# A change to a kernel

A Trainium2 kernel in raw Bass. Each change is traced through the code before it is run; then its result is given, and at the end why.

## The inputs

From the reference program:

~~~python
kernel_name = 'mk_flamingo_gated_d1_seqx_r8_4a3276'
~~~

The reference program's inputs, by name, type and shape:

~~~text
x: float32 [8, 128, 256]
ctx_2048: float32 [8, 128, 256]
g_xattn: float32 [1]
g_ffn: float32 [1]
L0_xattn_wq: float32 [256, 256]
L0_xattn_bq: float32 [256]
L0_xattn_wkv: float32 [512, 256]
L0_xattn_bkv: float32 [512]
L0_xattn_wp: float32 [256, 256]
L0_xattn_bp: float32 [256]
L0_ffn_gate_weight: float32 [64, 256]
L0_ffn_Wg: float32 [64, 176, 256]
L0_ffn_Wu: float32 [64, 176, 256]
L0_ffn_Wd: float32 [64, 256, 176]
L0_ffn_Sg: float32 [352, 256]
L0_ffn_Su: float32 [352, 256]
L0_ffn_Sd: float32 [256, 352]
~~~

## The kernel

This version passes the check below. Parts that the changes do not touch are left out, as marked.

~~~python
import concourse.bass as bass
from concourse import mybir
from contextlib import ExitStack
import numpy as np
P = 128
TILES, TOK, D = 8, 128, 256
T = TILES * TOK
HALF = T // 2
KC = D // P
HEADS, DH = 16, 16
VW = 32
ROWG = 4
HPC = HEADS // KC
EXPERTS, GROUPS, TOPG, TOPK = 64, 8, 3, 6
GSIZE = EXPERTS // GROUPS
# ... lines 16 to 24 stand in the diff
SPARE = T
LASTROW = T + CAP
ROWS = T + 2 * P
LOGIT_BANK = (7, 6)
SD_BANK = (4, 5, 6, 3)
SD_ORDER = (1, 0, 3, 2)
NORM2 = ((0, 4), (4, 7), (7, 8))
H_BANK = (0, 1, 4, 5)
V_BANK = (4, 6, 7, 4)
# ... lines 34 to 43 stand in the diff
MARK, CHOSEN = 1.0, 2.0
SCALE = 1.0 / float(np.sqrt(DH))
def gated_block(nc, a, out):
    f32, bf16, u32 = mybir.dt.float32, mybir.dt.bfloat16, mybir.dt.uint32
    ALU, ACT, AX = mybir.AluOpType, mybir.ActivationFunctionType, mybir.AxisListType
    ctx = ExitStack()
    with ctx:
        def sb(name, shape, dt=f32):
            return ctx.enter_context(nc.sbuf_tensor(name, shape, dt))
        def sem(name):
            return ctx.enter_context(nc.semaphore(name))
# ... lines 55 to 61 stand in the diff
                at[0] += n
                return arena[0:parts, at[0] - n:at[0]]
            return cut
        stream = sb("stream", [P, 20 * T])
        cut = carver(stream)
        cut(20 * T - 10 * T)
        kEO = cut(KC * TILES * 2 * TOK).rearrange("p (c b j t) -> p c b j t", c=KC, b=TILES, j=2)
# ... lines 69 to 78 stand in the diff
        w_rows, w_fix = [cut(4 * D).rearrange("p (c h) -> p c h", c=4) for _ in range(2)]
        wkv = cut(KC * 2 * D).rearrange("p (k h) -> p k h", k=KC)
        vpad = cut(TILES * HEADS * VW).rearrange("p (b h e) -> p b h e", b=TILES, h=HEADS)
        headsT = [cut(4 * TOK) for _ in range(2)]
        cut = carver(scratch)
        sact = cut(3 * T)
        sgate = [cut(512) for _ in range(2)]
        key, key2 = [cut(HALF) for _ in range(2)]
        lists = cut(2 * EXPERTS, CAP)
        first, once = [cut(CAP, CAP) for _ in range(2)]
        slots = cut(EXPERTS, CAP)
        cut(T - 3 * EXPERTS - 2 * CAP)
        overT = cut(T, EXPERTS)
        logit, pexp, over = [cut(TILES * EXPERTS).rearrange("p (b e) -> p b e", b=TILES) for _ in range(3)]
        eout = cut(TILES * (EXPERTS + 8 - TOPK)).rearrange("p (b e) -> p b e", b=TILES)
        sup = [cut(512) for _ in range(2)]
# ... lines 95 to 107 stand in the diff
        wqT = sb("wqT", [P, KC, D])
        wpT = sb("wpT", [P, KC, D], bf16)
        bqk = sb("bqk", [P, 4])
        bvp = sb("bvp", [P, 2, D])
# ... lines 112 to 119 left out
        ident = sb("ident", [P, P])
        identb = sb("identb", [P, P], bf16)
        before = sb("before", [P, P])
# ... lines 123 to 125 left out
        slotc = sb("slotc", [P, 2 + EXPERTS + 2])
        parity = slotc[:, 2 + EXPERTS:]
        tokv = xn[:, 0:4].rearrange("p b h -> p (b h)").rearrange("p (i t) -> p i t", i=2)
        zeros = sb("zeros", [P, 2 * ROW])
# ... lines 130 to 162 left out
        last = sb("last", [P, 4])
        order = sb("order", [2 * EXPERTS, CAP])
        reverse = sb("reverse", [CAP, CAP])
        slotv = sb("slotv", [CAP, 2, EXPERTS])
        empty = sb("empty", [CAP, EXPERTS])
        gidx = sb("gidx", [CAP, EXPERTS], u32)
# ... lines 169 to 186 stand in the diff
        pool_set, dve_chain, act_chain, pool_chain = sem("pool_set"), sem("dve_chain"), sem("act_chain"), sem("pool_chain")
        tanh_done, tbp_done, xp_done = sem("tanh_done"), sem("tbp_done"), sem("xp_done")
        consts_b = sem("consts_b")
        mv_done, bn_done, bn2_done, veps_done, rstd_done, nmr_done, xn_done = [
            sem(n) for n in ("mv_done", "bn_done", "bn2_done", "veps_done", "rstd_done", "nmr_done", "xn_done")]
        xq_done, xqT_psum, xqT_done = sem("xq_done"), sem("xqT_psum"), sem("xqT_done")
        w_done, w_psum, wT_done = sem("w_done"), sem("w_psum"), sem("wT_done")
        unit_psum, unit_done, odd_done, kbias_done = [sem(n) for n in ("unit_psum", "unit_done", "odd_done", "kbias_done")]
        v_psum, v_done = sem("v_psum"), sem("v_done")
        vpad_zero, headsT_done, heads_psum = sem("vpad_zero"), sem("headsT_done"), sem("heads_psum")
        s_psum, max_done, split_done, nm_psum, nm_done, st_psum, exp_done, pv_psum, norm_done, oq_done, att_chain, ors_done, round_done = [
            sem(n) for n in ("s_psum", "max_done", "split_done", "nm_psum", "nm_done", "st_psum", "exp_done",
                             "pv_psum", "norm_done", "oq_done", "att_chain", "ors_done", "round_done")]
        oT_psum, oT_done, y_psum, y1_done, x2_done = [
            sem(n) for n in ("oT_psum", "oT_done", "y_psum", "y1_done", "x2_done")]
        h_done, hT_psum, hT_done, logit_psum, shift_done, pexp_done = [
            sem(n) for n in ("h_done", "hT_psum", "hT_done", "logit_psum", "shift_done", "pexp_done")]
        wrow_done, sel_done, selT_psum, key_done, pos_psum, over_done, overT_psum, overT_done = [
            sem(n) for n in ("wrow_done", "sel_done", "selT_psum", "key_done", "pos_psum", "over_done",
                             "overT_psum", "overT_done")]
        selS_done, key_made = sem("selS_done"), sem("key_made")
        slotc_done, lists_done, lists_psum = sem("slotc_done"), sem("lists_done"), sem("lists_psum")
        order_done, slot_psum, idx_done = sem("order_done"), sem("slot_psum"), sem("idx_done")
# ... lines 210 to 220 stand in the diff
        @block.sync
        def _(sp):
            sp.dma_start(x[:, 0:4], a["x"][:, 0:4]).then_inc(got_x, 16)
            sp.dma_start(x[:, 4:8], a["x"][:, 4:8]).then_inc(got_x2, 16)
            sp.dma_start(w_rows[:, 0:2], a["w_rows"][:, 0:2]).then_inc(got_w, 16)
            sp.dma_start(wkv[:, :, 0:D], a["wkv"][:, :, 0:D]).then_inc(got_kv, 16)
            sp.dma_start(ctxT[:, :, 0:512], a["ctxT"][:, :, 0:512]).then_inc(got_ctx, 16)
            sp.dma_start(ctxT[:, :, 512:T], a["ctxT"][:, :, 512:T]).then_inc(got_ctx2, 16)
            sp.dma_start(w_rows[:, 2:4], a["w_rows"][:, 2:4]).then_inc(got_w2, 16)
            sp.dma_start(wkv[:, :, D:2 * D], a["wkv"][:, :, D:2 * D]).then_inc(got_w2, 16)
            sp.dma_start(gateT[:], a["gateT"]).then_inc(got_gate, 16)
            sp.dma_start(reverse[:], a["reverse"]).then_inc(got_reverse, 16)
            sp.wait_ge(pool_set, 1)
            sp.dma_start(table[T:ROWS].rearrange("(p a) h -> p (a h)", p=P), zeros[:]).then_inc(table_out, 16)
# ... lines 235 to 269 stand in the diff
                sp.dma_start(out[2 * j:2 * j + 2].rearrange("b p h -> p b h"), xn[:, 2 * j:2 * j + 2]).then_inc(stored, 16)
            sp.wait_ge(stored, 64)
        @block.gpsimd
        def _(pool):
            g = nc.gpsimd
            g.memset(zeros[:], 0.0).then_inc(pool_set, 1)
# ... lines 276 to 291 left out
            g.tensor_copy(identb[:], ident[:]).then_inc(consts_b, 1)
            g.tensor_copy(beforeb[:], before[:]).then_inc(consts_b, 1)
            pool.wait_ge(tbp_done, 1)
            for b in range(TILES):
                pool.wait_ge(xn_done, b + 1)
                g.tensor_tensor(x[:, b], x[:, b], bvp[:, 1], ALU.add).then_inc(xp_done, 1)
            def residual(m):
                pool.wait_ge(y1_done, m + 1)
                g.tensor_tensor(x[:, m], xq[:, m], x[:, m], ALU.add).then_inc(x2_done, 1)
            def heads_to_int(b):
                pool.wait_ge(ors_done, b + 1)
                g.tensor_scalar(xn[:, b], xq[:, b], ors[:, b:b + 1], ROUND, ALU.mult, ALU.add).then_inc(round_done, 1)
                pool.wait_ge(round_done, b + 1)
                g.tensor_scalar(oq[:, b], xn[:, b], ROUND, None, ALU.subtract).then_inc(oq_done, 1)
            def norm2_rstd(i):
                n = slice(*NORM2[i])
# ... lines 308 to 310 left out
            for b in range(1, TILES):
                if b >= 3:
                    residual(b - 3)
                if b == TILES - 1:
# ... lines 315 to 323 stand in the diff
            norm2_rstd(1)
            residual(TILES - 1)
            norm2_rstd(2)
            def shared_hidden(u):
# ... lines 328 to 331 left out
                g.tensor_tensor(sact[0:n, c * T + 512 * h:c * T + 512 * h + 512], sgate[u % 2][0:n], sup[u % 2][0:n], ALU.mult).then_inc(sact_done, 1)
            for u in range(3):
                shared_hidden(u)
            for i, t in enumerate((first, once)):
                g.tensor_tensor(t, ident[0:CAP, 0:CAP], slotc[0:CAP, i:i + 1].broadcast_to([CAP, CAP]), ALU.mult).then_inc(slotc_done, 1)
            pool.wait_ge(got_tokv, 16)
            pool.wait_ge(selS_done, 1)
# ... lines 339 to 371 stand in the diff
            act.dma_start(bqk[:], a["bqk"]).then_inc(got_small, 16)
            act.dma_start(gates[:], a["gates"].broadcast_to([P, 2])).then_inc(got_small, 16)
            for i, t in enumerate((ident, before)):
                act.dma_start(t[:], a["consts"][:, P * i:P * i + P]).then_inc(got_const, 16)
# ... lines 376 to 382 stand in the diff
                if what == "q":
                    s.activation(qT[:, c, 512 * half:512 * half + 512], bank[u % UNIT_BUF], ACT.Identity, bias=bqk[:, c:c + 1]).then_inc(unit_done, 1)
                else:
                    s.activation(kEO[:, c, 4 * half:4 * half + 4, 0], bank[u % UNIT_BUF].rearrange("p (b t) -> p b t", b=4), ACT.Identity,
                                 bias=kbias[:, c, 0:1], scale=parity[:, 0:1]).then_inc(unit_done, 1)
            def normalise(b):
                s.activation(xn[:, b], x[:, b], ACT.Identity, bias=nmr[:, b:b + 1], scale=rstd[:, b:b + 1]).then_inc(xn_done, 1)
            def xq_across(j):
                act.wait_ge(xqT_psum, j + 1)
                s.activation(xqT[:, :, 256 * j:256 * j + 256], bank[6 + j % 2][:].rearrange("p (k t) -> p k t", k=KC), ACT.Copy).then_inc(xqT_done, 1)
# ... lines 393 to 403 left out
            s.activation(wqT[:].rearrange("p k (c o) -> p c k o", c=2), bank[4].rearrange("p (c k o) -> p c k o", c=2, k=KC), ACT.Copy).then_inc(wT_done, 1)
# ... lines 405 to 414 left out
            s.activation(wpT[:].rearrange("p k (c o) -> p c k o", c=2), bank[5][:, 0:256].bitcast(bf16).rearrange("p (c k o) -> p c k o", c=2, k=KC), ACT.Copy).then_inc(wT_done, 1)
            def negmax_across(b):
# ... lines 417 to 419 left out
                s.activation(negmaxT[b % 2][:], bank[7][:, 256:256 + TOK // 2].bitcast(bf16), ACT.Copy).then_inc(nm_done, 1)
            def heads_out(b):
# ... lines 422 to 424 left out
                s.activation(headsT[b % 2], bank[6], ACT.Copy).then_inc(headsT_done, 1)
            def heads_row(m):
                act.wait_ge(oT_psum, m + 1)
                s.activation(oT[m % 2][:], bank[6][:, 0:TOK].bitcast(bf16).rearrange("p (k t) -> p k t", k=KC), ACT.Copy).then_inc(oT_done, 1)
            def second_norm(b):
                s.activation(rows[:, b, 0:D], x[:, b], ACT.Identity, bias=nmr[:, b:b + 1], scale=rstd[:, b:b + 1]).then_inc(h_done, 1)
            def h_across(j):
                act.wait_ge(hT_psum, j + 1)
                s.activation(hT[:, :, 256 * j:256 * j + 256], bank[H_BANK[j]][:].rearrange("p (k t) -> p k t", k=KC), ACT.Copy).then_inc(hT_done, 1)
            def silu_gate(u):
# ... lines 435 to 438 left out
                s.activation(sgate[u % 2][0:n], bank[2 * (u % 2)][0:n], ACT.Silu).then_inc(sgate_done, 1)
                s.activation(sup[u % 2][0:n], bank[2 * (u % 2) + 1][0:n], ACT.Copy).then_inc(sup_done, 1)
            def exponential(b, i):
# ... lines 442 to 444 left out
                s.activation(probs[b % 2].rearrange("p (c r t) -> p r c t", c=KC, r=ROWG)[:, 2 * i:2 * i + 2],
                             psum[:, ST_BANK + 2 * i:ST_BANK + 2 * i + 2].rearrange("p r (c t) -> p r c t", c=KC),
                             ACT.Exp, scale=SCALE).then_inc(exp_done, 1)
# ... lines 448 to 468 left out
            def exponentials(half):
                act.wait_ge(shift_done, half + 1)
# ... lines 471 to 485 left out
            s.activation(key2, bank[4][:, 0:HALF // 2].bitcast(bf16), ACT.Copy).then_inc(selS_done, 1)
            silu_gate(2)
            silu_gate(3)
            silu_gate(4)
            for j in range(2):
# ... lines 491 to 517 stand in the diff
                ins.then_inc(dve_chain, 1)
                dve.wait_ge(dve_chain, chain[0])
            def odd_out(u):
                what, c, half = units[u]
                dve.wait_ge(unit_done, u + 1)
                v.tensor_scalar(kEO[:, c, 4 * half:4 * half + 4, 1], bank[u % UNIT_BUF].rearrange("p (b t) -> p b t", b=4),
                                parity[:, 1:2], kbias[:, c, 1:2], ALU.mult, ALU.add).then_inc(odd_done, 1)
            def stats(b, done):
                v.bn_stats(stat[:, b], x[:, b]).then_inc(done, 1)
            def norm_scalars(done, base, meanwhile=lambda: None):
# ... lines 528 to 531 left out
                v.tensor_scalar(veps[:], mv[:, :, 1], EPS, None, ALU.add).then_inc(veps_done, 1)
                meanwhile()
                dve.wait_ge(rstd_done, base)
                v.scalar_tensor_tensor(out=nmr[:], in0=mv[:, :, 0], scalar=-1.0, in1=rstd[:], op0=ALU.mult, op1=ALU.mult).then_inc(nmr_done, 1)
# ... lines 536 to 542 left out
            def wq_fixed():
                dve.wait_ge(got_w, 16)
                fix_weights(0)
                for i in range(2):
                    v.tensor_scalar(w_rows[:, i], w_fix[:, i], ROUND, wsc[:, i:i + 1], ALU.subtract, ALU.mult).then_inc(w_done, 1)
# ... lines 548 to 556 left out
            def quantise(half):
                for b in range(4 * half, 4 * half + 4):
                    i = v.tensor_scalar(xn[:, b], xn[:, b], qrs[:, b:b + 1], ROUND, ALU.mult, ALU.add)
                    if b % 2:
                        link(i)
                        for n in (b - 1, b):
                            v.tensor_scalar(xq[:, n], xn[:, n], ROUND, qsc[:, n:n + 1], ALU.subtract, ALU.mult).then_inc(xq_done, 1)
# ... lines 564 to 570 left out
            def values_of(j):
                dve.wait_ge(v_psum, j + 1)
                for b in (2 * j, 2 * j + 1):
                    v.tensor_tensor(vpad[:, b, :, 0:DH], bank[V_BANK[j]][:, D * (b % 2):D * (b % 2) + D].rearrange("p (h d) -> p h d", h=HEADS),
                                    bvp[:, 0].rearrange("p (h d) -> p h d", h=HEADS), ALU.add).then_inc(v_done, 1)
            dve.wait_ge(got_small, 64)
            dve.wait_ge(got_const, 48)
            v.tensor_tensor(kbias[:], bqk[:, 2:4].unsqueeze(2).broadcast_to([P, KC, 2]), parity.unsqueeze(1).broadcast_to([P, KC, 2]), ALU.mult).then_inc(kbias_done, 1)
            v.tensor_reduce(pick[:], ident[:].rearrange("p (i h) -> p h i", h=HEADS), AX.X, ALU.max).then_inc(consts_b, 1)
# ... lines 580 to 587 left out
            v.tensor_scalar(bvp[:, 1], bvp[:, 1], tg[:, 0:1], None, ALU.mult).then_inc(tbp_done, 1)
# ... lines 589 to 593 left out
            for i in range(2):
                v.tensor_scalar(wp_int[:, i], w_fix[:, 2 + i], ROUND, None, ALU.subtract).then_inc(w_done, 1)
                v.tensor_scalar(wdiag[:, i], ident[:], wsc[:, 2 + i:3 + i], None, ALU.mult).then_inc(w_done, 1)
# ... lines 597 to 603 left out
            def split_max(b):
# ... lines 605 to 607 left out
                v.tensor_scalar(negmax[:, u, :, 0:HEADS], four_times, -1.0, None, ALU.mult).then_inc(split_done, 1)
                dve.wait_ge(split_done, 2 * b + 1)
                v.scalar_tensor_tensor(out=negmax[:, u, :, HEADS:2 * HEADS], in0=four_times, scalar=-1.0, in1=negmax[:, u, :, 0:HEADS],
                                       op0=ALU.mult, op1=ALU.subtract).then_inc(split_done, 1)
# ... lines 612 to 614 left out
            def heads_normalised(b, u):
# ... lines 616 to 618 left out
                v.tensor_tensor(xq_flat[:, bass.ds(b * D, D)].rearrange("p (h d) -> p h d", h=HEADS), heads_out[:, :, 0:DH],
                                rden[:, u].unsqueeze(2).broadcast_to([P, HEADS, DH]), ALU.mult).then_inc(norm_done, 1)
            def heads_scale(b):
                one = bass.ds(b, 1)
                dve.wait_ge(norm_done, b + 1)
                v.tensor_reduce(oamax[:, one], xq_flat[:, bass.ds(b * D, D)], AX.X, ALU.max, apply_absolute_value=True).then_inc(att_chain, 1)
# ... lines 625 to 685 left out
            def weights(half):
                n = four(half)
                dve.wait_ge(pexp_done, 4 * half + 4)
# ... lines 689 to 691 left out
                v.scalar_tensor_tensor(out=rows[:, n, D:ROW], in0=eout[:, n, 0:EXPERTS], scalar=CHOSEN, in1=pexp[:, n],
                                       op0=ALU.is_equal, op1=ALU.mult).then_inc(wrow_done, 1)
# ... lines 694 to 717 left out
            v.tensor_scalar(wscale[:], bank[5][:, 256:512], tg[:, 0:1], None, ALU.mult).then_inc(wT_done, 1)
# ... lines 719 to 728 left out
            v.tensor_scalar(xn[:, b], xq[:, b], ors[:, b:b + 1], ROUND, ALU.mult, ALU.add).then_inc(round_done, 1)
            dve.wait_ge(round_done, b + 1)
            v.tensor_scalar(oq[:, b], xn[:, b], ROUND, None, ALU.subtract).then_inc(oq_done, 1)
# ... lines 732 to 754 left out
            v.tensor_tensor(key, bank[4][:, 0:HALF // 2].bitcast(bf16), tokv[:, 0], ALU.mult).then_inc(key_made, 1)
# ... lines 756 to 760 left out
            def add_shared(j):
                dve.wait_ge(sd_psum, SD_ORDER.index(j) + 1)
                for b in (2 * j, 2 * j + 1):
                    v.scalar_tensor_tensor(out=x[:, b], in0=bank[SD_BANK[j]][:, D * (b % 2):D * (b % 2) + D], scalar=tg[:, 1:2],
                                           in1=x[:, b], op0=ALU.mult, op1=ALU.add).then_inc(base_done, 1)
# ... lines 766 to 768 left out
            v.scalar_tensor_tensor(out=over, in0=pos_bank, scalar=CAP - 1.0, in1=rows[:, :, D:ROW], op0=ALU.is_ge, op1=ALU.mult).then_inc(over_done, 1)
            for r in range(1, CAP // 8):
                round_(r)
                if r == 4:
                    dve.wait_ge(key_done, 1)
                    link(v.tensor_reduce(last[:, 0:1], key2, AX.X, ALU.max))
                    link(v.tensor_scalar(last[:, 1:2], last[:, 0:1], -1.0, T + 1.0, ALU.mult, ALU.add))
                    link(v.scalar_tensor_tensor(out=last[:, 2:3], in0=last[:, 0:1], scalar=0.0, in1=last[:, 1:2], op0=ALU.is_gt, op1=ALU.mult))
# ... lines 777 to 779 left out
            dve.wait_ge(slot_psum, 1)
            choice, other = [bank[7][0:CAP, 256 + EXPERTS * i:256 + EXPERTS * (i + 1)] for i in range(2)]
            link(v.tensor_copy(slots, choice))
# ... lines 783 to 837 stand in the diff
                    pe.wait_ge(unit_done, u - UNIT_BUF + 1)
                    pe.wait_ge(odd_done, min(u - UNIT_BUF + 1, 2))
                for k in range(KC):
# ... lines 841 to 990 left out
            def logits(j):
                pe.wait_ge(hT_done, j + 1)
                half = j // 2
# ... lines 994 to 1034 left out
            for b in range(TILES):
                half = b // 4
# ... lines 1037 to 1067 left out
            t.transpose(bank[7][0:CAP, 0:2 * EXPERTS], order[:], ident[:]).then_inc(lists_psum, 1)
# ... lines 1069 to 1072 left out
            for i, (w, src, w_last, src_last) in enumerate(((first, of_first, once, of_second), (reverse[:], of_second, once, of_first))):
                dst = bank[7][0:CAP, 256 + EXPERTS * i:256 + EXPERTS * (i + 1)]
                t.matmul(dst, w, src, start=True, stop=False)
                last = t.matmul(dst, w_last, src_last, start=False, stop=True)
            last.then_inc(slot_psum, 1)
# ... lines 1078 to 1119 stand in the diff
    notlast = np.where(slot == CAP - 1, 0.0, 1.0)
    spare = np.repeat(slot[:, None].astype(np.float64), EXPERTS, 1)
    spare[CAP - 1] = CAP + np.arange(EXPERTS)
    odd = (slot // DH % 2).astype(np.float64)
    c = np.concatenate([np.eye(P), np.triu(np.ones((P, P)), 1), notlast[:, None], 1 - notlast[:, None], spare, 1 - odd[:, None], odd[:, None]], 1)
    tok = np.arange(T).reshape(2, 1, HALF)
    tokv = np.repeat(np.stack([T - tok, tok + 1], 2), EXPERTS, 1).reshape(P, 2, HALF)
    reverse = np.zeros((CAP, CAP))
    reverse[:CAP - 1, :CAP - 1] = np.eye(CAP - 1)[::-1]
    return c.astype(np.float32), tokv.astype(np.float32), reverse.astype(np.float32)
def kernel(**inputs):
    import concourse.bacc as _bacc
    from concourse.bass_utils import run_bass_kernel_spmd as _run
    g = {k: np.asarray(v) for k, v in inputs.items()}
    n = lambda k: g["L0_" + k]
    lay = np.ascontiguousarray
# ... lines 1136 to 1143 stand in the diff
        "wkv": chunks(n("xattn_wkv").T),
        "w_rows": lay(np.concatenate([n("xattn_wq").reshape(2, P, D), n("xattn_wp").reshape(2, P, D)]).transpose(1, 0, 2)),
        "bqk": lay(np.concatenate([n("xattn_bq").reshape(2, P), n("xattn_bkv")[:D].reshape(2, P)]).T),
        "bvp": np.stack([n("xattn_bkv")[D:], n("xattn_bp")]),
        "gates": np.concatenate([g["g_xattn"], g["g_ffn"]])[None],
        "consts": consts,
# ... lines 1150 to 1157 stand in the diff
    nc = _bacc.Bacc("TRN2", target_bir_lowering=False, num_devices=1)
    a = {k: nc.dram_tensor(k + "_in", t.shape, mybir.dt.from_np(t.dtype), kind="ExternalInput").ap() for k, t in arrays.items()}
    out = nc.dram_tensor("out", (TILES, TOK, D), mybir.dt.float32, kind="ExternalOutput").ap()
# ... lines 1161 to 1163 left out
~~~

## The check

Each version is built for the chip and then run in the instruction-level simulator with its race detector on. The run must end, and the outputs must be finite and agree with the reference within bounds. A version can fail by a data race, a semaphore race, a deadlock, NaN or inf, wrong values, a read of memory that it has not written, or a refusal by the build. The simulator fills memory that was never written with NaN and refuses most reads of bytes that still belong to an earlier tile.

## Change 1, to the kernel above

~~~diff
--- before.py
+++ after.py
@@ -16,9 +16,9 @@
 CAP = 96
 M = 176
 MR = M - P
-GATE_AT = 64
-UP_COLS = [(0, P), (P, P), (2 * P, GATE_AT + MR)]
-WG = UP_COLS[2][0] + UP_COLS[2][1]
+WG = 2 * M
+ODD_AT = 64
+MAINW = KC * WG + D
 MS = 352
 SCH = [(0, 128), (128, 128), (256, 96)]
 ROW = D + EXPERTS
@@ -34,10 +34,13 @@
 UNIT_BUF = 4
 ST_BANK = 2
 Y_BANK = (7,) * (TILES - 2) + (5, 5)
-EARLY = 8
-RING = 16
+RING = 8
+PAIRS = RING // 2
 GBUF = 8
-OBUF = 4
+OBUF = 8
+ACCS = 3
+BEHIND = 3
+BASE = ACCS - 1
 EPS = 1e-5
 ROUND = 12582912.0
 LOWEST = -87.33
@@ -55,7 +58,7 @@
         def dram(name, shape, dt=f32):
             return nc.dram_tensor(name, shape, dt, kind="Internal").ap()
         table = dram("table", (ROWS, ROW))
-        acc = [dram(f"acc{i}", (ROWS, D)) for i in range(2)]
+        acc = [dram(f"acc{i}", (ROWS, D)) for i in range(ACCS)]
         def carver(arena):
             at = [0]
             def cut(n, parts=P):
@@ -69,10 +72,13 @@
         qT = cut(KC * T).rearrange("p (c t) -> p c t", c=KC)
         probs = [cut(HEADS * TOK) for _ in range(2)]
         cut = carver(stream)
-        wgu, wdn = [], []
-        for _ in range(RING):
-            wgu.append(cut(KC * WG).rearrange("p (k m) -> p k m", k=KC))
-            wdn.append(cut(2 * D).rearrange("p (c h) -> p c h", c=2))
+        wmain, wrem = [], []
+        for _ in range(2):
+            wmain += [cut(MAINW) for _ in range(RING)]
+            wrem += [cut(D, ODD_AT + MR) for _ in range(PAIRS)]
+        wgu = [w[:, 0:KC * WG].rearrange("p (k m) -> p k m", k=KC) for w in wmain]
+        wdn = [w[:, KC * WG:] for w in wmain]
+        third_sum = cut(TILES * D).rearrange("p (b h) -> p b h", b=TILES)
         scratch = sb("scratch", [P, 10880])
         cut = carver(scratch)
         xqT = cut(KC * T).rearrange("p (k t) -> p k t", k=KC)
@@ -95,13 +101,16 @@
         cut = carver(scratch)
         orow = [cut(D, CAP) for _ in range(OBUF)]
         gxT = [cut(KC * CAP).rearrange("p (k t) -> p k t", k=KC) for _ in range(2)]
-        silu, hid = [[cut(2 * CAP).rearrange("p (c t) -> p c t", c=2) for _ in range(2)] for _ in range(2)]
-        lastrow = cut(3 * D, EXPERTS).rearrange("p (i h) -> p i h", i=3)
+        silu, hid = [[cut(M, CAP) for _ in range(2)] for _ in range(2)]
+        hidT = [cut(CAP) for _ in range(4)]
+        hidR = [cut(CAP, ODD_AT + MR) for _ in range(2)]
+        lastrow = cut((ACCS + 1) * D, EXPERTS).rearrange("p (i h) -> p i h", i=ACCS + 1)
         cut = carver(scratch[:, 7 * T:])
         gx = [cut(ROW, CAP) for _ in range(GBUF)]
         x = sb("x", [P, TILES, D])
         xn = sb("xn", [P, TILES, D])
         xq = sb("xq", [P, TILES, D])
+        sums = [xn, xq, third_sum]
         ctxT = sb("ctxT", [P, KC, T])
         hT = ctxT
         wp_int = sb("wp_int", [P, 2, D], bf16)
@@ -169,18 +178,17 @@
         sidx = sb("sidx", [CAP, EXPERTS], u32)
         sgu = sb("sgu", [P, KC, 2, MS])
         sdn = sb("sdn", [P, 3, D])
-        gcol = [sb(f"gcol{i}", [CAP, 1], u32) for i in range(GBUF)]
-        scol = [sb(f"scol{i}", [CAP, 1], u32) for i in range(OBUF)]
         gw = [sb(f"gw{i}", [CAP, 1]) for i in range(2)]
         psum = ctx.enter_context(nc.psum_tensor("psum", [P, 8, 512], f32))
         bank = [psum[:, i] for i in range(8)]
         got_x, got_x2, got_w, got_w2, got_ctx, got_ctx2, got_kv, got_small, got_const, got_gate, got_tokv, got_shared, got_reverse = [
             sem(n) for n in ("got_x", "got_x2", "got_w", "got_w2", "got_ctx", "got_ctx2", "got_kv", "got_small", "got_const", "got_gate",
                              "got_tokv", "got_shared", "got_reverse")]
-        got_expert = [sem(f"got_expert{r}") for r in range(RING)]
+        got_main = [sem(f"got_main{r}") for r in range(2 * RING)]
+        got_rem = [sem(f"got_rem{r}") for r in range(2 * PAIRS)]
         got_rows = [sem(f"got_rows{i}") for i in range(GBUF)]
         table_out = sem("table_out")
-        acc_in = [sem(f"acc_in{i}") for i in range(2)]
+        acc_in = [sem(f"acc_in{i}") for i in range(ACCS)]
         got_last = sem("got_last")
         got_acc = [sem(f"got_acc{i}") for i in range(4)]
         stored = sem("stored")
@@ -210,11 +218,17 @@
         sup_done = sem("sup_done")
         sg_psum, sgate_done, sact_done, sd_psum, base_done = [
             sem(n) for n in ("sg_psum", "sgate_done", "sact_done", "sd_psum", "base_done")]
-        gT_psum, gxT_done, up_psum, silu_done, hid_done, down_psum, gw_done, orow_done, gcol_done, scol_done = [
-            sem(n) for n in ("gT_psum", "gxT_done", "up_psum", "silu_done", "hid_done", "down_psum", "gw_done",
-                             "orow_done", "gcol_done", "scol_done")]
+        gT_psum, gxT_done, up_psum, silu_done, hid_done, hidT_psum, hidT_done, down_psum, gw_done, orow_done, sidx_done = [
+            sem(n) for n in ("gT_psum", "gxT_done", "up_psum", "silu_done", "hid_done", "hidT_psum", "hidT_done", "down_psum",
+                             "gw_done", "orow_done", "sidx_done")]
+        hidR_done, landed = sem("hidR_done"), sem("landed")
         last_done, corr_psum, sum_done, y_done = [sem(n) for n in ("last_done", "corr_psum", "sum_done", "y_done")]
-        FILL = [2 * 16, 2 * 16]
+        FILL = 2 * 16
+        FIRST, LAPS = PAIRS + 1, EXPERTS // RING - 2
+        def main_slot(e):
+            return e if e < RING else RING + e % RING
+        def rem_slot(j):
+            return j if j < PAIRS else PAIRS + j % PAIRS
         units = [("k", 0, 0), ("k", 1, 0), ("q", 0, 0), ("q", 1, 0), ("k", 0, 1), ("k", 1, 1), ("q", 0, 1), ("q", 1, 1)]
         token_rows = lambda t, n: t.rearrange("(a p) h -> p a h", p=P)[:, n]
         block = ctx.enter_context(nc.Block())
@@ -235,35 +249,42 @@
             sp.dma_start(sgu[:], a["sgu"]).then_inc(got_shared, 16)
             sp.dma_start(sdn[:, 0:2], a["sdn"][0:2 * P].rearrange("(c p) h -> p c h", p=P)).then_inc(got_shared, 16)
             sp.dma_start(sdn[0:SCH[2][1], 2], a["sdn"][2 * P:MS]).then_inc(got_shared, 16)
-            def first_lap(r):
-                sp.dma_start(wgu[r], a["wgu"][r]).then_inc(got_expert[r], 16)
-                sp.dma_start(wdn[r][:, 0], a["wdn"][r, 0:P]).then_inc(got_expert[r], 16)
-                sp.dma_start(wdn[r][0:MR, 1], a["wdn"][r, P:M]).then_inc(got_expert[r], 16)
-            for r in range(EARLY):
-                first_lap(r)
+            def load(e, r):
+                sp.dma_start(wmain[r], a["wmain"][e]).then_inc(got_main[r], 16)
+            def load_rem(j, r):
+                sp.dma_start(wrem[r], a["wrem"][j]).then_inc(got_rem[r], 16)
+            for e in range(RING):
+                load(e, e)
+                if e % 2:
+                    load_rem(e // 2, e // 2)
             sp.wait_ge(oq_done, TILES)
             sp.dma_start(tokv, a["tokv"]).then_inc(got_tokv, 16)
             sp.wait_ge(pv_psum, TILES)
-            for r in range(EARLY, RING):
-                first_lap(r)
+            for e in range(RING, 2 * RING):
+                load(e, e)
+                if e % 2:
+                    load_rem(e // 2, e // 2)
             for b in range(0, TILES, 2):
                 sp.wait_ge(wrow_done, 1 + b // 4)
                 for n in (b, b + 1):
                     sp.dma_start(table[P * n:P * n + P], rows[:, n]).then_inc(table_out, 16)
-            with sp.Fori(0, EXPERTS // RING - 1) as lap:
+            with sp.Fori(0, LAPS) as lap:
                 for r in range(RING):
-                    sp.wait_ge(down_psum, lap * RING + r + 3)
-                    sp.nop(nofuse=True)
-                    e = bass.ds(lap * RING + RING + r, 1)
-                    sp.dma_start(wgu[r], a["wgu"][e].squeeze(0)).then_inc(got_expert[r], 16)
-                    sp.dma_start(wdn[r][:, 0], a["wdn"][e, 0:P].squeeze(0)).then_inc(got_expert[r], 16)
-                    sp.dma_start(wdn[r][0:MR, 1], a["wdn"][e, P:M].squeeze(0)).then_inc(got_expert[r], 16)
-            for i in range(2):
-                sp.wait_ge(acc_in[i], FILL[i] + 16 * EXPERTS // 2)
-            for i in range(2):
+                    if r % 2 == 0:
+                        sp.wait_ge(down_psum, lap * PAIRS + (PAIRS + r // 2 + 1))
+                        sp.nop(nofuse=True)
+                    e = bass.ds(lap * RING + (2 * RING + r), 1)
+                    load_from = a["wmain"][e].squeeze(0)
+                    sp.dma_start(wmain[RING + r], load_from).then_inc(got_main[RING + r], 16)
+                    if r % 2:
+                        j = bass.ds(lap * PAIRS + (2 * PAIRS + r // 2), 1)
+                        sp.dma_start(wrem[PAIRS + r // 2], a["wrem"][j].squeeze(0)).then_inc(got_rem[PAIRS + r // 2], 16)
+            for i in range(ACCS):
+                sp.wait_ge(acc_in[i], FILL + 16 * len(range(i, EXPERTS, ACCS)))
+            for i in range(ACCS):
                 sp.dma_start(lastrow[:, i], acc[i][LASTROW:LASTROW + EXPERTS]).then_inc(got_last, 16)
             for j in range(4):
-                for i, t in enumerate((xn, xq)):
+                for i, t in enumerate(sums):
                     sp.dma_start(t[:, 2 * j:2 * j + 2], token_rows(acc[i][0:T], slice(2 * j, 2 * j + 2))).then_inc(got_acc[j], 16)
             for j in range(4):
                 sp.wait_ge(y_done, j + 1)
@@ -315,9 +336,11 @@
                     norm2_rstd(0)
                 heads_to_int(b - 1)
             pool.wait_ge(pool_set, 1)
-            g.dma_start(acc[0][0:T].rearrange("(p a) h -> p a h", p=P),
-                        zeros[:, 0:D].unsqueeze(1).broadcast_to([P, TILES, D])).then_inc(acc_in[0], 16)
-            for i in range(2):
+            for i in range(ACCS):
+                if i != BASE:
+                    g.dma_start(acc[i][0:T].rearrange("(p a) h -> p a h", p=P),
+                                zeros[:, 0:D].unsqueeze(1).broadcast_to([P, TILES, D])).then_inc(acc_in[i], 16)
+            for i in range(ACCS):
                 g.dma_start(acc[i][T:ROWS].rearrange("(p a) h -> p (a h)", p=P), zeros[:, 0:2 * D]).then_inc(acc_in[i], 16)
             residual(TILES - 3)
             residual(TILES - 2)
@@ -339,33 +362,30 @@
             g.tensor_tensor(key2, key2, tokv[:, 1], ALU.mult).then_inc(key_done, 1)
             for u in range(3, 6):
                 shared_hidden(u)
-            def gather(i):
-                g.indirect_dma_start(gx[i], None, table, bass.IndirectOffsetOnAxis(gcol[i][:], 0)).then_inc(got_rows[i], 16)
+            def gather(e):
+                g.indirect_dma_start(gx[e % GBUF], None, table, bass.IndirectOffsetOnAxis(gidx[:, e:e + 1], 0)).then_inc(got_rows[e % GBUF], 16)
+            def scatter(e):
+                pool.wait_ge(orow_done, e + 1)
+                pool.wait_ge(acc_in[e % ACCS], FILL + 16 * (e // ACCS))
+                if e >= ACCS:
+                    pool.sem_inc(landed, 1)
+                g.indirect_dma_start(acc[e % ACCS], bass.IndirectOffsetOnAxis(sidx[:, e:e + 1], 0), orow[e % OBUF], None,
+                                     compute_op=ALU.add).then_inc(acc_in[e % ACCS], 16)
             pool.wait_ge(table_out, 16 * (TILES + 1))
+            pool.wait_ge(idx_done, 1)
             for e in range(GBUF):
-                pool.wait_ge(gcol_done, e + 1)
                 gather(e)
                 if e == 4:
                     pool.wait_ge(base_done, TILES)
-                    pool.wait_ge(acc_in[1], 16)
-                    g.dma_start(token_rows(acc[1][0:T], slice(0, TILES)), x[:]).then_inc(acc_in[1], 16)
-            def expert(e, half, r, more):
-                pool.wait_ge(scol_done, e + 1)
-                pool.wait_ge(orow_done, e + 3)
-                pool.wait_ge(acc_in[r % 2], FILL[r % 2] + 16 * half)
-                pool.nop(nofuse=True)
-                g.indirect_dma_start(acc[r % 2], bass.IndirectOffsetOnAxis(scol[r % OBUF][:], 0), orow[r % OBUF], None,
-                                     compute_op=ALU.add).then_inc(acc_in[r % 2], 16)
-                if more:
-                    pool.wait_ge(gcol_done, e + GBUF + 1)
-                    pool.nop(nofuse=True)
-                    gather(r % GBUF)
-            with pool.Fori(0, EXPERTS // RING - 1) as lap:
-                for r in range(RING):
-                    expert(lap * RING + r, lap * (RING // 2) + r // 2, r, True)
-            for r in range(RING):
-                e = EXPERTS - RING + r
-                expert(e, e // 2, r, e + GBUF < EXPERTS)
+                    pool.wait_ge(acc_in[BASE], 16)
+                    g.dma_start(token_rows(acc[BASE][0:T], slice(0, TILES)), x[:]).then_inc(acc_in[BASE], 16)
+            pool.wait_ge(sidx_done, 1)
+            for e in range(EXPERTS + BEHIND):
+                if e + GBUF < EXPERTS:
+                    pool.wait_ge(gw_done, e + 1)
+                    gather(e + GBUF)
+                if e >= BEHIND:
+                    scatter(e - BEHIND)
         @block.scalar
         def _(act):
             s = nc.scalar
@@ -376,7 +396,6 @@
             act.dma_start(slotc[:], a["consts"][:, 2 * P:]).then_inc(got_const, 16)
             for i in range(2):
                 act.dma_start(bvp[:, i], a["bvp"][i:i + 1].broadcast_to([P, D])).then_inc(got_small, 16)
-            act.sem_inc(orow_done, 2)
             def unit_out(u):
                 what, c, half = units[u]
                 act.wait_ge(unit_psum, u + 1)
@@ -491,27 +510,42 @@
                 act.wait_ge(overT_psum, j + 1)
                 s.activation(overT[:, 512 * j:512 * j + 512], bank[7][0:EXPERTS], ACT.Copy).then_inc(overT_done, 1)
             silu_gate(5)
-            def silu_of(e, p):
-                act.wait_ge(up_psum, e + 3)
-                act.wait_ge(hid_done, 2 * e + 2)
-                s.activation(silu[p][:, 0], bank[2 + p][:, 0:CAP], ACT.Silu).then_inc(silu_done, 1)
-                s.activation(silu[p][0:MR, 1], bank[2 + p][GATE_AT:GATE_AT + MR, 2 * CAP:3 * CAP], ACT.Silu).then_inc(silu_done, 1)
-            def weighted_rows(e):
-                p = e % 2
-                act.wait_ge(down_psum, e + 3)
-                act.wait_ge(gw_done, e + 1)
-                act.wait_ge(acc_in[p], FILL[p] + 16 * (e // 2) - 16)
-                s.activation(orow[e % OBUF], bank[4 + p][0:CAP, 0:D], ACT.Copy, scale=gw[p][:]).then_inc(orow_done, 1)
-            silu_of(0, 0)
-            for e in range(EXPERTS):
-                if e + 1 < EXPERTS:
-                    silu_of(e + 1, (e + 1) % 2)
-                weighted_rows(e)
+            def silu_of(e, r):
+                act.wait_ge(up_psum, e + 1)
+                act.nop(nofuse=True)
+                s.activation(silu[r % 2], bank[2 + r % 2][0:CAP, 0:M], ACT.Silu).then_inc(silu_done, 1)
+            def remainder(e, r):
+                rows_at = ODD_AT * (r % 2)
+                act.wait_ge(hidT_psum, e + 1)
+                act.nop(nofuse=True)
+                s.activation(hidR[r // 2 % 2][rows_at:rows_at + MR], bank[7][rows_at:rows_at + MR, CAP * (r % 2):CAP * (r % 2) + CAP], ACT.Copy).then_inc(hidR_done, 1)
+            def rows_out(j, q, free):
+                act.wait_ge(down_psum, j + 1)
+                if free:
+                    act.wait_ge(landed, j * 2 + 2 - OBUF)
+                act.nop(nofuse=True)
+                for i in range(2):
+                    s.activation(orow[(2 * q + i) % OBUF], bank[4 + i][0:CAP, 0:D], ACT.Copy).then_inc(orow_done, 1)
+            def pair(j, q, free):
+                silu_of(j * 2, 2 * q)
+                if q:
+                    remainder(j * 2 - 1, 2 * q - 1)
+                silu_of(j * 2 + 1, 2 * q + 1)
+                remainder(j * 2, 2 * q)
+                if q:
+                    rows_out(j - 1, q - 1, free)
+            for j in range(FIRST):
+                pair(j, j, False)
+            with act.Fori(0, LAPS) as lap:
+                for q in range(FIRST, FIRST + PAIRS):
+                    pair(lap * PAIRS + q, q, True)
+            for j in range(FIRST + PAIRS * LAPS, EXPERTS // 2):
+                pair(j, j, True)
+            remainder(EXPERTS - 1, EXPERTS - 1)
+            rows_out(EXPERTS // 2 - 1, EXPERTS // 2 - 1, True)
         @block.vector
         def _(dve):
             v = nc.vector
-            dve.sem_inc(gxT_done, 2)
-            dve.sem_inc(hid_done, 4)
             chain = [0]
             def link(ins):
                 chain[0] += 1
@@ -783,55 +817,70 @@
             link(v.scalar_tensor_tensor(out=empty[:], in0=slots, scalar=0.0, in1=other, op0=ALU.is_equal, op1=ALU.mult))
             link(v.tensor_tensor(slots, slots, empty[:], ALU.add))
             v.tensor_scalar(gidx[:], slots, -1.0, float(T), ALU.mult, ALU.add).then_inc(idx_done, 1)
-            dve.wait_ge(idx_done, 1)
-            def to_gather(e, i):
-                v.tensor_copy(gcol[i][:], gidx[:, e:e + 1]).then_inc(gcol_done, 1)
-            for e in range(GBUF):
-                to_gather(e, e)
             link(v.tensor_scalar(slotv[:, 1], slots, slotc[0:CAP, 0:1], None, ALU.mult))
             link(v.scalar_tensor_tensor(out=empty[:], in0=slotv[:, 1], scalar=0.0, in1=slotc[0:CAP, 2:2 + EXPERTS], op0=ALU.is_equal, op1=ALU.mult))
             link(v.tensor_scalar(slotv[:, 0], slotv[:, 1], -1.0, float(T), ALU.mult, ALU.add))
-            link(v.tensor_tensor(sidx[:], slotv[:, 0], empty[:], ALU.add))
+            v.tensor_tensor(sidx[:], slotv[:, 0], empty[:], ALU.add).then_inc(sidx_done, 1)
             for j in SD_ORDER[:3]:
                 add_shared(j)
-            def rows_across(e, u):
+            def rows_across(e, r):
                 dve.wait_ge(gT_psum, e + 1)
-                dve.wait_ge(up_psum, e + 1)
-                v.tensor_copy(gxT[u], bank[u][:, 0:KC * CAP].rearrange("p (k t) -> p k t", k=KC)).then_inc(gxT_done, 1)
-            def expert(e):
-                u = e % 2
-                dve.wait_ge(silu_done, 2 * e + 2)
-                dve.wait_ge(down_psum, e + 1)
-                v.tensor_tensor(hid[u][:, 0], silu[u][:, 0], bank[2 + u][:, CAP:2 * CAP], ALU.mult).then_inc(hid_done, 1)
-                v.tensor_tensor(hid[u][0:MR, 1], silu[u][0:MR, 1], bank[2 + u][0:MR, 2 * CAP:3 * CAP], ALU.mult).then_inc(hid_done, 1)
-                if e + 2 < EXPERTS:
-                    rows_across(e + 2, u)
-                dve.wait_ge(got_rows[e % GBUF], 16 * (e // GBUF + 1))
-                dve.wait_ge(orow_done, e + 1)
-                v.tensor_scalar(gw[u][:], gx[e % GBUF][:, D + e:D + e + 1], slotc[0:CAP, 0:1], slotc[0:CAP, 1:2], ALU.mult, ALU.add).then_inc(gw_done, 1)
-                dve.wait_ge(acc_in[u], FILL[u] + 16 * (e // 2) - 16)
-                v.tensor_copy(scol[e % OBUF][:], sidx[:, e:e + 1]).then_inc(scol_done, 1)
-                if e + GBUF < EXPERTS:
-                    to_gather(e + GBUF, e % GBUF)
+                dve.nop(nofuse=True)
+                v.tensor_copy(gxT[r % 2], bank[r % 2][:, 0:KC * CAP].rearrange("p (k t) -> p k t", k=KC)).then_inc(gxT_done, 1)
+            def token_weights(e, r):
+                v.tensor_scalar(gw[r % 2][:], gx[r % GBUF][:, bass.ds(e + D, 1)], slotc[0:CAP, 0:1], slotc[0:CAP, 1:2], ALU.mult, ALU.add).then_inc(gw_done, 1)
+            def hidden(e, r):
+                dve.wait_ge(silu_done, e + 1)
+                dve.wait_ge(gw_done, e + 1)
+                dve.nop(nofuse=True)
+                v.scalar_tensor_tensor(out=hid[r % 2], in0=silu[r % 2], scalar=gw[r % 2][:], in1=bank[2 + r % 2][0:CAP, M:2 * M],
+                                       op0=ALU.mult, op1=ALU.mult).then_inc(hid_done, 1)
+            def hidden_across(e, r):
+                dve.wait_ge(hidT_psum, e + 1)
+                dve.nop(nofuse=True)
+                v.tensor_copy(hidT[r % 4], bank[6][:, 0:CAP]).then_inc(hidT_done, 1)
+            def pair(j, q, more):
+                if q:
+                    hidden_across(j * 2 - 1, 2 * q - 1)
+                if more:
+                    rows_across(j * 2 + 2, 2 * q + 2)
+                hidden(j * 2, 2 * q)
+                if more:
+                    token_weights(j * 2 + 2, 2 * q + 2)
+                hidden_across(j * 2, 2 * q)
+                if more:
+                    rows_across(j * 2 + 3, 2 * q + 3)
+                hidden(j * 2 + 1, 2 * q + 1)
+                if more:
+                    token_weights(j * 2 + 3, 2 * q + 3)
             rows_across(0, 0)
+            token_weights(0, 0)
             add_shared(SD_ORDER[3])
             rows_across(1, 1)
-            for e in range(EXPERTS):
-                expert(e)
-            dve.wait_ge(got_last, 32)
-            v.tensor_tensor(lastrow[:, 2], lastrow[:, 0], lastrow[:, 1], ALU.add).then_inc(last_done, 1)
+            token_weights(1, 1)
+            for j in range(FIRST):
+                pair(j, j, True)
+            with dve.Fori(0, LAPS) as lap:
+                for q in range(FIRST, FIRST + PAIRS):
+                    pair(lap * PAIRS + q, q, True)
+            for j in range(FIRST + PAIRS * LAPS, EXPERTS // 2):
+                pair(j, j, j + 1 < EXPERTS // 2)
+            hidden_across(EXPERTS - 1, EXPERTS - 1)
+            dve.wait_ge(got_last, 16 * ACCS)
+            for i in range(1, ACCS):
+                v.tensor_tensor(lastrow[:, ACCS], lastrow[:, ACCS if i > 1 else 0], lastrow[:, i], ALU.add).then_inc(last_done, 1)
+                dve.wait_ge(last_done, i)
             for j in range(4):
-                dve.wait_ge(got_acc[j], 32)
+                dve.wait_ge(got_acc[j], 16 * ACCS)
                 two = xn[:, 2 * j:2 * j + 2]
-                v.tensor_tensor(two, two, xq[:, 2 * j:2 * j + 2], ALU.add).then_inc(sum_done, 1)
-                dve.wait_ge(sum_done, j + 1)
+                for i in range(1, ACCS):
+                    v.tensor_tensor(two, two, sums[i][:, 2 * j:2 * j + 2], ALU.add).then_inc(sum_done, 1)
+                    dve.wait_ge(sum_done, (ACCS - 1) * j + i)
                 dve.wait_ge(corr_psum, j + 1)
                 v.tensor_tensor(two, two, bank[j][:].rearrange("p (b h) -> p b h", b=2), ALU.add).then_inc(y_done, 1)
         @block.tensor
         def _(pe):
             t = nc.tensor
-            pe.sem_inc(up_psum, 2)
-            pe.sem_inc(down_psum, 2)
             def unit(u):
                 what, c, h = units[u]
                 if u >= UNIT_BUF:
@@ -1078,42 +1127,71 @@
             pe.wait_ge(sact_done, 6)
             shared_down(3)
             shared_down(2)
-            def rows_across(e):
-                pe.wait_ge(got_rows[e % GBUF], 16 * (e // GBUF + 1))
+            def rows_across(e, r, times):
+                pe.wait_ge(got_rows[r % GBUF], times * 16 + 16 * (r // GBUF + 1))
+                pe.nop(nofuse=True)
+                for k in range(KC):
+                    last = t.transpose(bank[r % 2][:, CAP * k:CAP * k + CAP], gx[r % GBUF][:, P * k:P * k + P], ident[0:CAP, 0:CAP])
+                last.then_inc(gT_psum, 1)
+            def up(e, r, times):
+                slot = main_slot(r)
+                pe.wait_ge(got_main[slot], 16 if r < RING else times * 16 + 16 * (r // RING))
                 pe.wait_ge(gxT_done, e + 1)
+                pe.nop(nofuse=True)
                 for k in range(KC):
-                    last = t.transpose(bank[e % 2][:, CAP * k:CAP * k + CAP], gx[e % GBUF][:, P * k:P * k + P], ident[0:CAP, 0:CAP])
-                last.then_inc(gT_psum, 1)
-            def up(e):
-                pe.wait_ge(got_expert[e % RING], 48 * (e // RING + 1))
-                pe.wait_ge(gxT_done, e + 3)
-                pe.wait_ge(hid_done, 2 * e + 2)
-                for i, (c0, n) in enumerate(UP_COLS):
-                    for k in range(KC):
-                        last = t.matmul(bank[2 + e % 2][0:n, CAP * i:CAP * i + CAP], wgu[e % RING][:, k, c0:c0 + n], gxT[e % 2][:, k],
-                                        start=(k == 0), stop=(k == KC - 1))
+                    last = t.matmul(bank[2 + r % 2][0:CAP, 0:WG], gxT[r % 2][:, k], wgu[slot][:, k], start=(k == 0), stop=(k == KC - 1))
                 last.then_inc(up_psum, 1)
-            def down(e):
-                pe.wait_ge(hid_done, 2 * e + 6)
-                pe.wait_ge(orow_done, e + 1)
-                for c, n in enumerate((P, MR)):
-                    last = t.matmul(bank[4 + e % 2][0:CAP, 0:D], hid[e % 2][0:n, c], wdn[e % RING][0:n, c], start=(c == 0), stop=(c == 1))
+            def hidden_across(e, r):
+                rows_at = ODD_AT * (r % 2)
+                pe.wait_ge(hid_done, e + 1)
+                if r:
+                    pe.wait_ge(hidT_done, e)
+                    pe.wait_ge(hidR_done, e)
+                pe.nop(nofuse=True)
+                t.transpose(bank[6][:, 0:CAP], hid[r % 2][:, 0:P], ident[0:CAP, 0:CAP])
+                t.transpose(bank[7][0:rows_at + MR, CAP * (r % 2):CAP * (r % 2) + CAP], hid[r % 2][:, P - rows_at:M], ident[0:CAP, 0:CAP]).then_inc(hidT_psum, 1)
+            def down(j, q, times):
+                slot = rem_slot(q)
+                pe.wait_ge(got_rem[slot], 16 if q < PAIRS else times * 16 + 16 * (q // PAIRS))
+                pe.wait_ge(hidT_done, j * 2 + 2)
+                pe.wait_ge(hidR_done, j * 2 + 2)
+                if q:
+                    pe.wait_ge(orow_done, j * 2)
+                pe.nop(nofuse=True)
+                for i in range(2):
+                    t.matmul(bank[4 + i][0:CAP, 0:D], hidT[(2 * q + i) % 4], wdn[main_slot(2 * q + i)], start=True, stop=False)
+                for i in range(2):
+                    rows_at = slice(ODD_AT * i, ODD_AT * i + MR)
+                    last = t.matmul(bank[4 + i][0:CAP, 0:D], hidR[q % 2][rows_at], wrem[slot][rows_at], start=False, stop=True)
                 last.then_inc(down_psum, 1)
-            rows_across(0)
-            rows_across(1)
-            up(0)
+            def pair(j, q, times, more):
+                up(j * 2, 2 * q, times)
+                if q:
+                    hidden_across(j * 2 - 1, 2 * q - 1)
+                if more:
+                    rows_across(j * 2 + 2, 2 * q + 2, times)
+                up(j * 2 + 1, 2 * q + 1, times)
+                hidden_across(j * 2, 2 * q)
+                if more:
+                    rows_across(j * 2 + 3, 2 * q + 3, times)
+                if q:
+                    down(j - 1, q - 1, times)
+            rows_across(0, 0, 0)
+            rows_across(1, 1, 0)
             pe.wait_ge(base_done, TILES)
-            for e in range(EXPERTS):
-                if e + 1 < EXPERTS:
-                    up(e + 1)
-                if e + 2 < EXPERTS:
-                    rows_across(e + 2)
-                down(e)
-            pe.wait_ge(last_done, 1)
-            pe.wait_ge(hid_done, 2 * EXPERTS + 4)
+            for j in range(FIRST):
+                pair(j, j, 0, True)
+            with pe.Fori(0, LAPS) as lap:
+                for q in range(FIRST, FIRST + PAIRS):
+                    pair(lap * PAIRS + q, q, lap, True)
+            for j in range(FIRST + PAIRS * LAPS, EXPERTS // 2):
+                pair(j, j, 0, j + 1 < EXPERTS // 2)
+            hidden_across(EXPERTS - 1, EXPERTS - 1)
+            down(EXPERTS // 2 - 1, EXPERTS // 2 - 1, 0)
+            pe.wait_ge(last_done, ACCS - 1)
             for j in range(4):
                 for b in (2 * j, 2 * j + 1):
-                    last = t.matmul(bank[j][:, D * (b % 2):D * (b % 2) + D], overT[:, P * b:P * b + P], lastrow[:, 2], start=True, stop=True)
+                    last = t.matmul(bank[j][:, D * (b % 2):D * (b % 2) + D], overT[:, P * b:P * b + P], lastrow[:, ACCS], start=True, stop=True)
                 last.then_inc(corr_psum, 1)
 def constants():
     slot = np.arange(P)
@@ -1136,8 +1214,10 @@
     consts, tokv, reverse = constants()
     chunks = lambda t: lay(t.reshape(KC, P, -1).transpose(1, 0, 2))
     wg, wu = n("ffn_Wg"), n("ffn_Wu")
-    gap = np.zeros((EXPERTS, GATE_AT - MR, D), wg.dtype)
-    wgu = np.concatenate([wg[:, :P], wu[:, :P], wu[:, P:], gap, wg[:, P:]], 1)
+    wdn = n("ffn_Wd").transpose(0, 2, 1)
+    wgu = np.concatenate([wg, wu], 1).reshape(EXPERTS, WG, KC, P).transpose(0, 3, 2, 1).reshape(EXPERTS, P, KC * WG)
+    wrem = np.zeros((EXPERTS // 2, ODD_AT + MR, D), wdn.dtype)
+    wrem[:, 0:MR], wrem[:, ODD_AT:] = wdn[0::2, P:], wdn[1::2, P:]
     arrays = {
         "x": lay(g["x"].transpose(1, 0, 2)),
         "ctxT": chunks(g["ctx_2048"].reshape(T, D).T),
@@ -1150,8 +1230,8 @@
         "tokv": tokv,
         "reverse": reverse,
         "gateT": chunks(n("ffn_gate_weight").T),
-        "wgu": lay(wgu.reshape(EXPERTS, WG, KC, P).transpose(0, 3, 2, 1)),
-        "wdn": lay(n("ffn_Wd").transpose(0, 2, 1)),
+        "wmain": lay(np.concatenate([wgu, wdn[:, 0:P]], 2)),
+        "wrem": wrem,
         "sgu": lay(np.stack([n("ffn_Sg"), n("ffn_Su")]).reshape(2, MS, KC, P).transpose(3, 2, 0, 1)),
         "sdn": lay(n("ffn_Sd").T),
     }
~~~

### Trace

1. Hunks in order.
 - Constants: `WG = 352`, `MAINW = 960`, `RING = 8`, `PAIRS = 4`, `OBUF = 8`, `ACCS = 3`, `BASE = 2`.
 - DRAM: three accumulators.
 - `stream` is recut into `wmain`, `wrem`, `third_sum`; `scratch` into `orow`, `silu`, `hid`, `hidT`, `hidR`, `lastrow`.
 - `gcol`/`scol` and their semaphores go; `got_main`, `got_rem`, `hidT_*`, `hidR_done`, `landed`, `sidx_done` come.
 - SP: new weight loads and sums.
 - Pool: fills for three accumulators, unrolled gather and scatter by index column.
 - ACT, DVE, PE: experts in pairs with `Fori`; the head-start `sem_inc` lines are gone.
 - Host: `wmain` and `wrem` packed.

2. Do the cuts of `stream` fit? 2·(8·960 + 4·256) = 17408, plus `third_sum` 2048 = 19456 of 20480 floats. The earlier tenant kEO/qT/probs begins at 10240. The early loads end at 8704. The second set spans 8704 to 17408 and is issued after `sp.wait_ge(pv_psum, TILES)`, when the attention matmuls have read their operands. `third_sum` is loaded only at the end.

3. `scratch`: `orow` 0–2048, `gxT` to 2432, `silu`/`hid` to 3136, `hidT` to 3520, `hidR` to 3712, `lastrow` to 4736. The older cut has `sact` 0–3072, `sgate` to 4096, `key`/`key2` to 5120, `lists` and `slots` after that. New overlaps are therefore `sgate` and the keys. Is `sgate` still being read when `hid[1]` or `hidT` is written? PE passes `pe.wait_ge(sact_done, 6)` before any expert work, and that is Pool's last read. `gxT` overlies `sact`, but its first write follows `gT_psum`, after `shared_down(2)` in PE order; the Trainium skill's TensorE page says matmuls complete in program order. `lastrow` is filled after all scatters, long after the keys. `slots` and `overT` lie above 4736.

4. Gathers into `gx` (7168–9728) overlie `logit`, `pexp`, `over`, `eout`, `sup[0]`. The old first gather waited on a copy that followed `idx_done`; the new waits on `idx_done` itself, with no other engine's wait lost between. Slots 6 and 7 reach `sup[0]` but come after `pool.wait_ge(base_done, TILES)`, which implies Pool's products are finished. The transposes of `over` sit in omitted lines.

5. Weight counts. Slots 8–15: `up` in the loop has r = 10..17. Lap 0, e = 10: 16. Lap 0, e = 16: slot 8, 16·(16//8) = 32, its second load. Lap 5, e = 57: r = 17, 80 + 32 = 112, slot 9's seventh load (9, 17, …, 57). Tail e = 63: 112, slot 15. Remainders: `down(28)` waits 112 on slot 4, loaded for pairs 4, 8, …, 28, seven times. The reload wait is `down_psum >= lap*4 + 4 + r//2 + 1`; lap 0, r = 0 waits for 5, meaning pair 4 (experts 8, 9) is finished, and slot 8 is theirs. One load is in flight per semaphore.

6. Loop coverage: static pairs 0–4, laps 5–28, tail 29–31. Laps advance e by 8, so r%2, r%4, r%8 and q%2 match the true expert.

7. Removed head starts: do waits still count them? `up_psum e+1`, `hid_done e+1`, `gxT_done e+1`, `orow_done e+1` and `down_psum j+1` are all plain counts now. Agrees.

8. Overwrites with no explicit wait.
 - `gxT[0]` for e = 2j+2: DVE waits `gT_psum 2j+3`; those transposes stand behind `up(2j)` on PE.
 - `silu[0]`, bank 2 for 2j+2: PE reaches `up(2j+2)` after `hidden_across(2j)`, which waited `hid_done 2j+1`, hence after both readers.
 - `hid[0]`: DVE `hidden_across(2j-1)` waited `hidT_psum 2j` first.
 - `hidT[e%4]` and `hidR`: the transposes of 2j follow `down(j-2)` on PE.
 - Banks 6 and 7: PE waits `hidT_done e` and `hidR_done e`, so ACT on bank 7 never meets the next transpose.
 - Banks 4 and 5: `orow_done j*2` covers `rows_out(j-1)`.
 - `gw[0]`: `hidden(2j)` reads it and `token_weights(2j+2)` writes it later, both on DVE. The skill's Vector page makes the later op start after the pipe drains, and it is the read that comes first.
 - `gx` slot: `gw_done e+1` follows DVE's `gT_psum` wait, so both readers are finished.

9. `orow` reuse: scatter e waits for scatter e-3 and then increments `landed` to e-2. `rows_out(j)` overwrites rows 2j-8 and 2j-7 and asks for 2j-6. At j = 4 that is 2: scatters 0 and 1. At j = 31 it is 56, reached at scatter 58, whose rows came from `rows_out(29)`. No cycle.

10. Deadlock elsewhere? Pool at trip e waits `gw_done e+1`; for e = 2j+2 that needs `hidden(2j)`, and ACT ahead of it has only `rows_out(j-2)`, asking `landed` 2j-10, while scatter 2j-2 has already been reached. Scatter 2j needs `down(j)`, which sits behind `rows_across(2j+5)`; gather 2j+5 went out at trip 2j-3. On PE, `hidden_across(2j)` needs DVE's copy of 2j-1 and ACT's remainder of 2j-1; both depend on earlier PE work, including `up(2j)`. `hidden(2j+1)` sits behind `rows_across(2j+3)`, which PE issues after `hidden_across(2j)`. At the start, `base_done` needs gather 0 only. It progresses.

11. Operands. `up`: lhsT [128,96], rhs [128,352], output 352 columns in one bank. `hidden` has one PSUM tensor input. The odd transpose takes columns 64..175, 112 of them, so rows 64..111 hold columns 128..175, the remainder. `hidR` and `wrem` both start at partition 64, a legal row tile, for 48 rows. Rows 48..63 of `hidR` are unwritten and unread. Bank 5's full-height matmul and its 64-row remainder are serial accumulation, and the neighbouring matmul of the other row tile goes to bank 4, so two different partial row tiles never share a bank.

12. Values. Moving `gw` into `hid` scales rows before a linear map; the last slot keeps weight 1 for `lastrow`. `FILL` = 32 holds for each accumulator: two zero fills for 0 and 1, tail plus `x` for 2. The final waits count 22, 21, 21. The sums chain waits `sum_done` 2j+i; `last_done` 2 precedes the corrections; `got_last` and `got_acc` reach 48. Host packing gives [P, KC, WG], then Wd rows 0..127, matching the views.

13. Semaphores: the visible ones come to roughly 150, below the 256 on the core, of which some are reserved. Strided index columns `gidx[:, e:e+1]` give one u32 per partition; the Trainium skill does not forbid them.

14. No fault found. The riskiest new access is ACT's write of `orow` slots under `landed`; `act.wait_ge(landed, j * 2 + 2 - OBUF)` closes it. Residual doubt lies with omitted lines and builder rules on register expressions. The forecast is a pass.

Verdict before the run: it passes the check (chance of passing: 87 in 100).

### Result

The version failed with a data race.

~~~text
RaceCondition: Single-core race (core 0)
WRITE(gw0) without proper synchronization with prior op READ(gw0) which is DVE instruction #292, but this WRITE is only synchronized with DVE instructions through #288.
Prior Instruction I-1994 : DVE TensorScalarPtr out=[dt.float32@scratch_set+2784:[[10880, 96], [1, 176]]] in=[dt.float32@scratch_set+2432:[[10880, 96], [1, 176]], dt.float32@gw0_set:[[1, 96], [1, 1]], dt.float32@psum_set+1200:[[4096, 96], [1, 176]]] op0=AluOpType.mult reverse0=False op1=AluOpType.mult reverse1=False apply_transpose=False is_tensor_scalar_addr=False is_scalar_tensor_tensor=True is_tensor_tensor_scan=False negate_second_output=False  update:S[hid_done]++1
Current Instruction I-1995 : DVE TensorScalarPtr out=[dt.float32@gw0_set:[[1, 96], [1, 1]]] in=[dt.float32@scratch_set+8066:[[10880, 96], [1, 1]], dt.float32@slotc_set:[[68, 96], [1, 1]], dt.float32@slotc_set+1:[[68, 96], [1, 1]]] op0=AluOpType.mult reverse0=False op1=AluOpType.add reverse1=False apply_transpose=False is_tensor_scalar_addr=False is_scalar_tensor_tensor=False is_tensor_tensor_scan=False negate_second_output=False  update:S[gw_done]++1
~~~

## Trying a fix

The message says that `I-1995` writes `gw0` while `I-1994`, DVE instruction #292, may still be reading it; DVE's own waits cover it only through #288. `I-1994` is `hidden(0, 0)`: it reads `scratch` +2432 (`silu[0]`), `gw0` and bank 2, and increments `hid_done`. `I-1995` is `token_weights(2, 2)`: it reads `scratch` +8066, that is 7168 + 2·320 + D + 2, and writes `gw[r % 2]`. Nothing stands between them in `pair`. Step 8 trusted the drain and the program order. The line that sets it off is `token_weights`, which the change wrote without a wait. A repair can wait for `hidden(e - 2)`, hence `hid_done` at `e - 1`. Placed in `token_weights`, it covers both parities, the laps and the tail. No same slip shows elsewhere in the printed pair code.

~~~diff
--- before.py
+++ after.py
@@ -829,4 +829,7 @@
                 v.tensor_copy(gxT[r % 2], bank[r % 2][:, 0:KC * CAP].rearrange("p (k t) -> p k t", k=KC)).then_inc(gxT_done, 1)
             def token_weights(e, r):
+                if r >= 2:
+                    dve.wait_ge(hid_done, e - 1)
+                    dve.nop(nofuse=True)
                 v.tensor_scalar(gw[r % 2][:], gx[r % GBUF][:, bass.ds(e + D, 1)], slotc[0:CAP, 0:1], slotc[0:CAP, 1:2], ALU.mult, ALU.add).then_inc(gw_done, 1)
             def hidden(e, r):
~~~

For expert e the wait counts hidden products 0 to e - 2, so the last reader of that `gw` buffer has completed before the write. That product is already issued just ahead on DVE, so no cycle arises. Experts 0 and 1 have no earlier reader and skip the wait. The risks are the register expression `e - 1`, which resembles waits already present, and a later race, possibly resting on omitted lines, that this first message hid. A pass is likely. Chance of passing: 85 in 100.

The patched version passed the check.

The run confirms that a wait for `hid_done` at `e - 1` before each rewrite of a `gw` buffer closes the race; the patched version was not run on a chip. It cures the fault by ordering the read before the write, and keeps every part of the change. It gives up any overlap of `token_weights(e, r)` with the end of `hidden` for e - 2. The added `nop` was not tested alone.

## Why change 1 failed

The deciding rule comes from the message: the checker wants synchronisation even for a write that follows a read on one engine. Queue order alone does not give it. Before the change ACT read the buffer in `weighted_rows`, and `dve.wait_ge(orow_done, e + 1)` protected it.

Harm on a chip was not shown. By the Trainium skill's Vector page this write is not held, since all operands start in quadrant 0, so it may start early; the stale cases measured there are reads after writes.

The trace in hindsight. Step 8 went wrong: "`gw[0]`: `hidden(2j)` reads it and `token_weights(2j+2)` writes it later, both on DVE." It reached the exact pair, then closed it on the pipe drain instead of a semaphore. It took half of the Vector page, which also says that an instruction that is not held starts earlier.

The removed code showed the need. Moving the reader to DVE dropped the wait on `orow_done` without a substitute. Step 7 checked only that the remaining counts agreed, and did not ask what that wait had protected.

The weight counts of step 5 and the `landed` values of step 9 hold.

To carry over. When a change moves a buffer's reader onto the engine that rewrites it, and drops the cross-engine wait, find a semaphore path from that read to the next write. Queue order on VectorE does not satisfy this checker, and the drain does not cover an instruction that is not held.
